# A change to a kernel

A Trainium2 kernel in raw Bass. Each change is traced through the code before it is run; then its result is given, and at the end why.

## The inputs

From the reference program:

~~~python
kernel_name = 'mk_recurrent_d4_jaxref_r8_f5cb34'
~~~

The reference program's inputs, by name, type and shape:

~~~text
L0_attn_X: float32 [2, 1024, 128]
L0_attn_Wq: float32 [2048, 128]
L0_attn_Wk: float32 [2048, 128]
L0_attn_Wv: float32 [2048, 128]
L0_attn_Wo: float32 [128, 2048]
L0_attn_lambda_q1: float32 [8, 128]
L0_attn_lambda_k1: float32 [8, 128]
L0_attn_lambda_q2: float32 [8, 128]
L0_attn_lambda_k2: float32 [8, 128]
L0_attn_rms_scale: float32 [256]
L0_ffn_w1_w: float32 [512, 128]
L0_ffn_w1_s: float32 [512]
L0_ffn_w2_w: float32 [512, 128]
L0_ffn_w2_s: float32 [512]
L0_ffn_h1_w: float32 [512, 512]
L0_ffn_h1_s: float32 [512]
L0_ffn_h2_w: float32 [512, 512]
L0_ffn_h2_s: float32 [512]
L0_ffn_w3_w: float32 [128, 512]
L0_ffn_w3_s: float32 [128]
L1_attn_W_qkv: float32 [384, 128]
L1_attn_W_o: float32 [128, 128]
L1_ffn_gate_w: float32 [8, 128]
L1_ffn_expert_w1: float32 [8, 128, 256]
L1_ffn_expert_w2: float32 [8, 256, 128]
L1_ffn_ln_gamma: float32 [128]
L1_ffn_ln_beta: float32 [128]
L2_attn_attn_circuit_params: float32 [16, 8]
L2_attn_ffn_circuit_params: float32 [16]
L2_attn_w1: float32 [512, 16]
L2_attn_b1: float32 [512]
L2_attn_w2: float32 [128, 512]
L2_attn_b2: float32 [128]
L2_attn_gamma1: float32 [128]
L2_attn_beta1: float32 [128]
L2_attn_gamma2: float32 [128]
L2_attn_beta2: float32 [128]
L2_ffn_gate_w: float32 [16, 128]
L2_ffn_Wg: float32 [16, 512, 128]
L2_ffn_Wu: float32 [16, 512, 128]
L2_ffn_Wd: float32 [16, 128, 512]
L2_ffn_Sg: float32 [256, 128]
L2_ffn_Su: float32 [256, 128]
L2_ffn_Sd: float32 [128, 256]
L3_attn_W1: float32 [128, 384]
L3_attn_b1: float32 [384]
L3_attn_W2: float32 [128, 128]
L3_attn_b2: float32 [128]
L3_ffn_kernel: float32 [128, 128]
L3_ffn_bias: float32 [128]
L3_ffn_a: float32 [128, 16]
L3_ffn_b: float32 [16, 128]
~~~

## The kernel

This version passes the check below. Parts that the changes do not touch are left out, as marked.

~~~python
import math
from contextlib import ExitStack
import numpy as np
import concourse.bass as bass
from concourse import mybir
F32 = mybir.dt.float32
F32R = mybir.dt.float32r
BF16 = mybir.dt.bfloat16
U32 = mybir.dt.uint32
I32 = mybir.dt.int32
ALU = mybir.AluOpType
ACT = mybir.ActivationFunctionType
AX = mybir.AxisListType
ADD, SUB, MUL, MAX, MIN = ALU.add, ALU.subtract, ALU.mult, ALU.max, ALU.min
T = 2048
# ... lines 16 to 23 left out
class Prog:
# ... lines 25 to 31 left out
    def op(self, e, fn, *after):
        t = Tok(e)
        self.q[e].append((fn, self._flat(after) + self.floor[e], t, False))
        self.floor[e] = []
        self.last[e] = t
        for d in self.q[e][-1][1]:
            d.used = True
        return t
# ... lines 40 to 62 left out
    def emit(self, nc, ctx):
        sems = {e: ctx.enter_context(nc.semaphore("s_" + e)) for e in self.ENGINES}
# ... lines 65 to 72 left out
        for e, d in self.dmas.items():
            for n, t in enumerate(d):
# ... lines 75 to 100 left out
        self.free = []
class Ring:
    def __init__(self, aps):
        self.slots = [Slot(a) for a in aps]
        self.n = 0
    def next(self):
        s = self.slots[self.n % len(self.slots)]
        self.n += 1
        return s
# ... lines 110 to 139 left out
def build(nc, A, out, dbg=None):
    P = Prog()
    ctx = ExitStack()
    with ctx:
        uses = {}
        def sb(name, shape, dt=F32, where=None):
            uses[name] = uses.get(name, 0) + 1
            if uses[name] > 1:
                name = f"{name}_{uses[name]}"
            return (where or ctx).enter_context(nc.sbuf_tensor(name, shape, dt))
        PS = ctx.enter_context(nc.psum_tensor("PS", [128, 8, 512], F32))
        def bank(b, n=1):
            return PS[:, b:b + n, :].rearrange("p b c -> p (b c)")
# ... lines 153 to 155 left out
        t_c = P.dma("sp", lambda e: e.dma_start(C[:, :], A["consts"][:, 0:ncol]))
        X = sb("X", [128, NT, 128])
        t_x = P.dma("sp", lambda e: e.dma_start(X[:, :, :], A["L0_attn_X"].rearrange("b (n p) d -> p (b n) d", p=128)))
        def cst(k, rows=slice(0, 128)):
# ... lines 160 to 167 left out
        XNT = sb("XNT", [128, T])
# ... lines 169 to 171 left out
        def dve(fn, *after):
            return P.op("dve", fn, *after)
# ... lines 174 to 179 left out
        def copy(e, o, i, *after):
            if e == "act":
                return P.op("act", lambda g: g.activation(o, i, ACT.Copy), *after)
            return P.op(e, lambda g: g.tensor_copy(o, i), *after)
        def tt(e, o, a, b, op, *after):
            return P.op(e, lambda g: g.tensor_tensor(o, a, b, op), *after)
        def ts(e, o, a, s1, s2, op0, op1, *after):
            if s2 is None:
                return P.op(e, lambda g: g.tensor_scalar(o, a, s1, None, op0), *after)
            return P.op(e, lambda g: g.tensor_scalar(o, a, s1, s2, op0, op1), *after)
# ... lines 190 to 194 left out
        def mm(o, l, r, start, stop, *after, skip=False):
            return P.op("pe", lambda g: g.matmul(o, l, r, start=start, stop=stop, skip_group_check=skip), *after)
# ... lines 197 to 203 left out
        def mm3(o, l, r, start, stop, *after):
            mm(o, l[0], r[0], start, False, *after)
            mm(o, l[0], r[1], False, False)
            return mm(o, l[1], r[0], False, stop)
# ... lines 208 to 210 left out
        def stats(src, mean, var, *after):
# ... lines 212 to 217 left out
            a2 = ts("dve", mean, mean, 0.5, None, MUL, None, a)
            b2 = tt("dve", d, d, d, MUL, b)
            b3 = ts("dve", d, d, 0.25, None, MUL, None, b2)
            return stt(var, var, 1.0 / 128, d, MUL, ADD, c, b3, a2)
        def norm(src, dst, *after):
# ... lines 223 to 225 left out
            return [ts("dve", dst[:, i, :], src[:, i, :], mean[:, i:i + 1], r[:, i:i + 1], SUB, MUL, b)
                    for i in range(NT)]
        def to_T(src, toks, banks, sink):
            ring = Ring([bank(b) for b in banks])
# ... lines 230 to 234 left out
        def layer0():
            with ExitStack() as L:
                H, S2 = 8, 1.0 / math.sqrt(128)
                LI = 0.8 - 0.6 * math.exp(-0.3)
                xh, xl = sb("xh", [128, T], F32R, L), sb("xl", [128, T], F32R, L)
                lam_q = XNT[:, :].rearrange("p (i n) -> p i n", i=2)
# ... lines 241 to 244 left out
                tl = [P.dma("sp", lambda e, i=i, n=n: e.dma_start(
                    lam[i], A[n].rearrange("(o h) d -> o (h d)", o=1).to_broadcast([128, 1024])))
                    for i, n in enumerate(("L0_attn_lambda_q1", "L0_attn_lambda_k1", "L0_attn_lambda_q2", "L0_attn_lambda_k2"))]
                tn = norm(X, XN, t_x)
                xt = []
                def sink(c, ps, t):
                    cs = slice(512 * c, 512 * c + 512)
                    r = split(ps, xh[:, cs], xl[:, cs], t)
# ... lines 253 to 260 left out
                t_lam = ts("dve", nlam, nlam, -LI, None, ADD, None, d)
                ST = sb("ST", [128, T], F32, L)
# ... lines 263 to 268 left out
        def attn0(K, H, S2, LI, xh, xl, xt, nlam, t_lam, ST):
# ... lines 270 to 276 left out
            E = [XNT[:, :].rearrange("p (j c) -> p j c", j=2), G[:, :, :].rearrange("p (j n) d -> p j (n d)", j=2)]
# ... lines 278 to 285 left out
            S = [Slot(bank(0, 2)), Slot(bank(2, 2))]
            TB = Ring([bank(4), bank(5)])
            OB = Slot(bank(6)[:, 0:256])
            PJ = Slot(bank(7))
# ... lines 290 to 293 left out
            t_r = P.dma("sp", lambda e: e.dma_start(rms[:, :], A["L0_attn_rms_scale"].rearrange("(c p) -> p c", p=128),
                                                    allow_slow_non_contiguous=True))
            rms_t = ts("dve", rms[:, :], rms[:, :], 1.0 - LI, None, MUL, None, t_r)
            units = [(b, h) for b in range(2) for h in range(H)]
            loads, wo_loads, wdone, wodone = {}, {}, {}, {}
            def load_w(u):
                h = units[u][1]
                loads[u] = [P.dma("sp", lambda e, n=n, i=i: e.dma_start(wraw[:, u % 2, i, :], A[n][:, h * 256:h * 256 + 256]),
                                  wdone.get(u - 2)) for i, n in enumerate(("WqT", "WkT", "WvT"))]
            def load_wo(u):
                h = units[u][1]
                wo_loads[u] = P.dma("sp", lambda e: e.dma_start(
                    woraw[:, u % 2, :, :], A["WoT"][h * 256:h * 256 + 256, :].rearrange("(c p) d -> p c d", p=128)), wodone.get(u - 2))
# ... lines 307 to 313 left out
            PB.slots = [PJ, TB.slots[0], TB.slots[1]]
# ... lines 315 to 323 left out
            def out_weights(u):
                wr = woraw[:, u % 2, :, :]
                c = [ts("pool", woraw[:, u % 2, c, :], woraw[:, u % 2, c, :], rms[:, c:c + 1], None, MUL, None, wo_loads[u], rms_t)
# ... lines 327 to 333 left out
            def project(u, wi, half, ck):
# ... lines 335 to 337 left out
                cs = slice(x0 + 512 * ck, x0 + 512 * ck + 512)
                ws = slice(128 * half, 128 * half + 128)
                t = mm3(s.ap, (wh[:, wi, ws], wl[:, wi, ws]), (xh[:, cs], xl[:, cs]), True, True, w_t[u], xt, s.free)
                o = slice(512 * ck, 512 * ck + 512)
# ... lines 342 to 350 left out
            def values(u, k2):
                x0 = 1024 * units[u][0]
                s = take()
                for kt in (2 * k2, 2 * k2 + 1):
                    cs = slice(x0 + 128 * kt, x0 + 128 * kt + 128)
                    t = mm3(s.ap[:, 256 * (kt % 2):256 * (kt % 2) + 256], (xh[:, cs], xl[:, cs]), (wh[:, 2, :], wl[:, 2, :]), True, True,
# ... lines 357 to 370 left out
            def scores(g, half, beside):
# ... lines 372 to 382 left out
                m = dve(lambda e: e.tensor_reduce(nm[:, half, i:i + 1], s.ap, AX.X, MAX, negate=True), t)
# ... lines 384 to 404 left out
            def turn(g, g4):
# ... lines 406 to 411 left out
                cs = slice(512 * g4, 512 * g4 + 512)
                hi, lo = dth[:, g % 2, cs], dtl[:, g % 2, cs]
# ... lines 414 to 419 left out
            def av(g, hf):
                u, i = divmod(g, 8)
                for kt in range(4 * hf, 4 * hf + 4):
                    cs = slice(128 * kt, 128 * kt + 128)
                    t = mm3(OB.ap, (dth[:, g % 2, cs], dtl[:, g % 2, cs]), (vh[:, kt, :], vl[:, kt, :]),
# ... lines 425 to 437 left out
            def factors(u):
                s1, a_, b_ = ss[:, u % 2, 0, :], sc[:, 3, :], sc[:, 4, :]
                a = tt("pool", a_, s1, s1, MUL, f_t[8 * u + 7])
                a = ts("pool", a_, a_, 1e-5, None, MUL, None, a)
                b = ts("pool", b_, sc[:, 9 + u % 2, :], 1.0 / 256, None, MUL, None, f_t[8 * u + 7])
# ... lines 443 to 448 left out
            def turn_out(u, i2):
# ... lines 450 to 458 left out
                at = slice(256 * (i2 % 2), 256 * (i2 % 2) + 256)
# ... lines 460 to 464 left out
            def out_proj(u, ck):
                b, h = units[u]
                cs = slice(0, 512)
                take()
                ot = [ot_t[u, 2 * ck], ot_t[u, 2 * ck + 1]]
                mm3(PJ.ap, (woh[:, 0, :], wol[:, 0, :]), (oth[:, 0, cs], otl[:, 0, cs]), True, False, wo_t[u], ot, PJ.free)
                t = mm3(PJ.ap, (woh[:, 1, :], wol[:, 1, :]), (oth[:, 1, cs], otl[:, 1, cs]), False, True)
# ... lines 472 to 545 left out
        def ffn0(K, xh, xl, ST):
# ... lines 547 to 553 left out
            def col(name, n):
                v = sb("c" + name, [128, n], F32, K)
                return v, P.dma("sp", lambda e: e.dma_start(v[:, :], A[name].rearrange("(c p) -> p c", p=128),
                                                            allow_slow_non_contiguous=True))
            (w1h, w1l), t1 = wload("w1", [128, 512], A["w1T"])
            (w2h, w2l), t2 = wload("w2", [128, 512], A["w2T"])
            (g1h, g1l), t3 = wload("g1", [128, 4, 512], A["h1T"].rearrange("(c p) n -> p c n", p=128))
            (g2h, g2l), t4 = wload("g2", [128, 4, 512], A["h2T"].rearrange("(c p) n -> p c n", p=128))
            (w3h, w3l), t5 = wload("w3", [128, 4, 128], A["w3T"].rearrange("(c p) n -> p c n", p=128))
# ... lines 563 to 570 left out
            R = Ring([bank(i) for i in range(8)])
# ... lines 572 to 574 left out
            for c in range(4):
                cs = slice(512 * c, 512 * c + 512)
# ... lines 577 to 584 left out
                for m in range(4):
                    ms = slice(128 * m, 128 * m + 128)
                    pa, pb_ = R.next(), R.next()
                    a = mm3(pa.ap, (w1h[:, ms], w1l[:, ms]), (xh[:, cs], xl[:, cs]), True, True, t1, pa.free)
                    bb = mm3(pb_.ap, (w2h[:, ms], w2l[:, ms]), (xh[:, cs], xl[:, cs]), True, True, t2, pb_.free)
                    tm = tmp.next()
                    s_ = fn(tm.ap, pa.ap, ACT.Silu, s1[:, m:m + 1], 0.0, a, d1, tm.free)
                    pa.free = [s_]
                    v = stt(tm.ap, pb_.ap, s2[:, m:m + 1], tm.ap, MUL, MUL, bb, s_, d2)
                    pb_.free = [v]
                    put(0, m, v, tm)
                for j, (gh, gl), sv, dd, tw in ((0, (g1h, g1l), s3, d3, t3), (1, (g2h, g2l), s4, d4, t4)):
                    hh, hl = hb[b][j]
                    for m in range(4):
                        ms = slice(128 * m, 128 * m + 128)
                        pa = R.next()
# ... lines 601 to 604 left out
                        s_ = fn(tm.ap, pa.ap, ACT.Gelu, sv[:, m:m + 1], 0.0, a, dd, tm.free)
                        pa.free = [s_]
                        put(j + 1, m, s_, tm)
                    hfree[b][j] = a
                hh, hl = hb[b][2]
                pa = R.next()
# ... lines 611 to 615 left out
                s_ = fn(g_.ap, pa.ap, ACT.Silu, s5[:, 0:1], 0.0, a, d5, g_.free)
                pa.free = [s_]
                p_ = tt("dve", ST[:, cs], ST[:, cs], g_.ap, MUL, s_)
                g_.free = [p_]
                pb_ = R.next()
# ... lines 621 to 626 left out
        def load(tile, src, *after, slow=False):
            return P.dma("sp", lambda e: e.dma_start(tile, src, allow_slow_non_contiguous=slow), *after)
        def bcast_rows(K, name, n):
            v = sb("b_" + name, [128, n], F32, K)
            return v[:, :], load(v[:, :], A[name].rearrange("(o n) -> o n", o=1).to_broadcast([128, n]))
        def prep(K, xh, xl):
            tn = norm(X, XN, t_x)
            xt, xf = [], []
            def sink(c, ps, t):
                cs = slice(512 * c, 512 * c + 512)
                w = copy("act", XNT[:, cs], ps, t)
                a = copy("act", xh[:, cs], ps, t)
                b = tt("dve", xl[:, cs], XNT[:, cs], f(xh[:, cs]), SUB, a, w)
                xt.extend([a, b])
                xf.append(w)
                return [w, a]
            to_T(XN, tn, (0, 1, 2, 3), sink)
            return xt, xf, tn
# ... lines 645 to 650 left out
        def wsplit2(K, name, shape, src, eng="pool"):
            raw = sb("r_" + name, shape, F32, K)
            hi, lo = sb("h_" + name, shape, F32R, K), sb("l_" + name, shape, F32R, K)
            d = load(raw[:], src)
# ... lines 655 to 657 left out
        def ffn1(xh, xl, xt, xf):
            with ExitStack() as K:
                gw = sb("gw", [128, 8], F32, K)
                t_g = load(gw[:, :], A["gate1T"])
                selb = sb("selb", [8, 1024], BF16, K)
                self_ = sb("self", [8, 1024], F32, K)
                t_s = copy("dve", selb[:, :], self_[:, :], load(self_[:, :], A["consts"][0:8, off["sel8"][0]:off["sel8"][1]]))
                lg, pr, oh, cd = [sb(n, [128, NT, 8], F32, K) for n in ("lg", "pr", "oh", "cd")]
                v = sb("v16", [128, 6, NT], F32, K)
                ohT = sb("ohT", [8, T], BF16, K)
# ... lines 668 to 671 left out
                xmh, xml = sb("xmh", [128, 2, T], F32R, K), sb("xml", [128, 2, T], F32R, K)
                tmp = Ring([sb(f"t1_{i}", [128, 512], F32, K)[:, :] for i in range(4)])
                hh = Ring([(sb(f"hh_{i}", [128, 512], F32R, K), sb(f"hl_{i}", [128, 512], F32R, K)) for i in range(4)])
                YS = sb("YS", [128, T], F32, K)
                YT = sb("YT", [128, NT, 128], F32, K)
                ps = bank(4)[:, 0:128].rearrange("p (n e) -> p n e", e=8)
                for i in range(NT):
                    t = mm(ps[:, i, :], XNT[:, 128 * i:128 * i + 128], gw[:, :], True, True, xf, t_g)
                a = dve(lambda g: g.tensor_reduce(v[:, 0, :], ps, AX.X, MAX), t)
# ... lines 681 to 685 left out
                a = dve(lambda g: g.tensor_reduce(v[:, 2, :], pr[:], AX.X, MAX), a)
                b = ts("dve", v[:, 3, :], v[:, 2, :], 1e-8, None, ADD, None, a)
# ... lines 688 to 692 left out
                a = dve(lambda g: g.tensor_reduce(v[:, 5, :], cd[:], AX.X, MAX), a)
                a = tt("dve", oh[:], cd[:], bc(v[:, 5, :], [128, NT, 8]), ALU.is_equal, a)
                tb = Ring([bank(5), bank(6)])
# ... lines 696 to 702 left out
                BC = Ring([bank(6), bank(7)])
                HP = Ring([bank(4), bank(5)])
                BC.slots[0].free = BC.slots[1].free = HP.slots[0].free = HP.slots[1].free = t_oh
# ... lines 706 to 708 left out
                def wload(e):
                    i = e % 2
                    d = [load(w1r[:, i, :], A["L1_ffn_expert_w1"][e], wfree[i]),
                         load(w2r[:, i, :, :], A["L1_ffn_expert_w2"][e].rearrange("(c p) d -> p c d", p=128), wfree[i])]
# ... lines 713 to 718 left out
                for e in range(8):
# ... lines 720 to 722 left out
                    for c in range(4):
                        cs = slice(512 * c, 512 * c + 512)
                        s = BC.next()
                        t = mm(s.ap, selb[:, 128 * e:128 * e + 128], ohT[:, cs], True, True, t_s, t_oh, s.free)
                        r1 = tt("dve", xmh[:, i, cs], f(xh[:, cs]), s.ap, MUL, t, xt, mfree[i])
                        r2 = tt("dve", xml[:, i, cs], f(xl[:, cs]), s.ap, MUL, t)
                        s.free = [r1, r2]
                        xm_t.append([r1, r2])
                    for c in range(4):
                        cs = slice(512 * c, 512 * c + 512)
                        for m in range(2):
                            s = HP.next()
                            ms = slice(128 * m, 128 * m + 128)
                            t = mm3(s.ap, (w1h[:, i, ms], w1l[:, i, ms]), (xmh[:, i, cs], xml[:, i, cs]), True, True, wts[e], xm_t[c], s.free)
# ... lines 737 to 750 left out
                t_y = [copy("act", YS[:, 512 * c:512 * c + 512], bank(c), last) for c in range(4)]
                tb = Ring([bank(4), bank(5), bank(6), bank(7)])
                r_all = []
                for c in range(4):
                    s = tb.next()
                    for j in range(4):
                        n = 4 * c + j
                        t = tr(s.ap[:, 128 * j:128 * j + 128], YS[:, 128 * n:128 * n + 128], t_y, mfree, BC.slots[0].free, BC.slots[1].free)
# ... lines 759 to 763 left out
        def down1(p, w2h, w2l, wts, wfree):
            e, c, m, hb, tk = p
            i = e % 2
            t = mm3(bank(c), (w2h[:, i, m, :], w2l[:, i, m, :]), (hb.ap[0][:, :], hb.ap[1][:, :]),
# ... lines 768 to 772 left out
        def attn_weights(K, E, kind):
# ... lines 774 to 781 left out
            R, WV, zr, b1r = early[:, 0:384], early[:, 384:512], early[:, 512:1024], early[:, 1024:1408]
            t_w = load(R, A["WqkvT"] if kind == 1 else A["L3_attn_W1"])
            t_wo = load(WO[:, :], A["W1oT"] if kind == 1 else A["L3_attn_W2"])
            if kind == 1:
                part = lambda w: R[:, 128 * w:128 * w + 128].rearrange("p (h d) -> p h d", h=16)
            else:
                part = lambda w: R[:, :].rearrange("p (h t d) -> p t h d", h=16, t=3)[:, w]
            t_z = pool(lambda g: g.memset(zr[:, :], 0.0))
            t_w4 = []
            t_wv = copy("pool", WV[:, :].rearrange("p (h d) -> p h d", h=16), part(2), t_w)
            for w in range(2):
# ... lines 793 to 796 left out
                t_w4 += [copy("pool", W4h[:, w, :, 3, :], z8, t_z), copy("pool", W4l[:, w, :, 3, :], z8, t_z)]
            m3 = cst("m3")
            a = [copy("pool", bq[:, 0, :], zr[:, 0:4], t_z),
                 copy("pool", bq[:, 1, :], m3[:, 2:3].to_broadcast([128, 4]))]
            t_b1 = b2r = t_b2 = None
            if kind == 3:
                t_b1 = load(b1r, A["L3_attn_b1"].rearrange("(o n) -> o n", o=1).to_broadcast([128, 384]))
                b2r, t_b2 = b2[:, :], load(b2[:, :], A["L3_attn_b2"].rearrange("(o n) -> o n", o=1).to_broadcast([128, 128]))
                b1v = A["L3_attn_b1"].rearrange("(q h t d) -> t h d q", q=4, h=4, t=3)
                a = [load(bq[32 * hh + 8 * g3:32 * hh + 8 * g3 + 8, w, :], b1v[w, hh], a, slow=True)
                     for w in range(2) for g3 in range(3) for hh in range(4)]
            t_b = [ts("pool", bm[:, w, :], bq[:, w, :], m3[:, w:w + 1], None, MUL, None, a) for w in range(2)]
            t_id = copy("pool", identb[:, :], ident)
            if kind == 1:
                t_mk = copy("pool", mk[:, :], cst("band"))
            else:
                t_mk = [copy("pool", mk[:, 0:128], cst("caus")), copy("pool", mk[:, 128:256], cst("causT"))]
            va = VA[:, 0:NT * 144].rearrange("p (n h c) -> p n h c", n=NT, c=9)
            t_1 = [pool(lambda g: g.memset(va[:, :, :, 8:9], 1.0)), pool(lambda g: g.memset(VA[:, NT * 144:], 0.0))]
            def values(xf):
                t_v = []
                for c in range(4):
                    B = bank(4 + c)
                    for j in range(4):
                        n = 4 * c + j
                        t = mm(B[:, 128 * j:128 * j + 128], XNT[:, 128 * n:128 * n + 128], WV[:, :], True, True, xf, t_wv)
                    o = va[:, 4 * c:4 * c + 4, :, 0:8]
                    i4 = B.rearrange("p (n h d) -> p n h d", n=4, h=16)
                    for j in range(4):
                        if kind == 3:
                            bv = b1r.rearrange("p (h t d) -> p t h d", t=3, d=8)[:, 2]
                            t_v.append(tt("dve", o[:, j], i4[:, j], bv, ADD, t, t_b1))
                        else:
                            t_v.append(copy("dve", o[:, j], i4[:, j], t))
                P.floor["pe"].extend(t_v)
            return (W4h, W4l, t_w4, WO, t_wo, b2r, t_b2, bq, bm, t_b, identb, t_id, mk, t_mk, VA, t_1), values
        def attn_small(kind, xh, xl, xt, xf, weights):
            W4h, W4l, t_w4, WO, t_wo, b2r, t_b2, bq, bm, t_b, identb, t_id, mk, t_mk, VA, t_1 = weights
            with ExitStack() as K:
                m3 = cst("m3")
                AO = XN
                W = 1024 if kind == 3 else 256
# ... lines 839 to 850 stand in the diff
                P2 = sb("P2", [128, 2, 4, 4], F32, K)
                AVS = Ring([sb(f"AVS{i}", [128, 512], F32, K)[:, :] for i in range(2)])
                SB = [Slot(bank(i)) for i in range(5)]
                RS, CS = Ring([]), Ring([])
                AVB = [Slot(bank(5)), Slot(bank(6))]
                MI = Slot(bank(7))
# ... lines 857 to 863 stand in the diff
                quads = [(b, q) for b in range(2) for q in range(4)]
                NH = 4 * len(quads)
                k_t, q_t, mt, ex_t, ets = {}, {}, {}, {}, {}
                def project(n, w, ck, MI=MI):
                    b, q = quads[n]
                    cs = slice(1024 * b + 512 * ck, 1024 * b + 512 * ck + 512)
                    o = slice(512 * ck, 512 * ck + 512)
                    wf = lambda x: x[:, w, 4 * q:4 * q + 4, :, :].rearrange("p h g c -> p (h g c)")
                    t = mm3(MI.ap, (wf(W4h), wf(W4l)), (xh[:, cs], xl[:, cs]), True, True, t_w4, xt, MI.free)
                    h_ = hm.next()
                    e1 = fn(h_.ap, MI.ap, ACT.Identity, m3[:, w:w + 1], bm[:, w, q:q + 1], t, t_b, h_.free)
                    MI.free = [e1]
                    if w:
                        ks = KS[n % 3]
                        e2 = stt(ks.ap[:, o], MI.ap, bq[:, w, q:q + 1], f(h_.ap), ADD, SUB, e1, ks.free)
                        MI.free.append(e2)
                        k_t.setdefault(n, []).append(e2)
                    else:
                        for hh in range(4):
                            s = QH[n % 3][hh]
                            r = slice(32 * hh, 32 * hh + 32)
                            e2 = stt(s.ap[r, o], MI.ap[r, :], bq[r, w, q:q + 1], f(h_.ap)[r, :], ADD, SUB, e1, s.free)
                            MI.free.append(e2)
                            q_t.setdefault((n, hh), []).append(e2)
                    h_.free = [e2]
                def rows(x):
                    n, hh = divmod(x, 4)
                    s, ks, M = QH[n % 3][hh], KS[n % 3], MM[n % 2]
                    col = slice(32 * hh + 24, 32 * hh + 25)
                    steps = []
                    after = [q_t[n, hh], k_t[n]]
                    def reduce(o, i, t):
                        return dve(lambda g: g.tensor_reduce(o, i, AX.X, MAX, negate=True), t, t_mm, mm_free[n % 2])
                    if kind == 3:
# ... lines 898 to 904 left out
                        for i, c0, c1, first in parts:
                            def step(i=i, c0=c0, c1=c1, first=first):
                                b_ = RS.next()
                                wd = max(c1 - c0, 256)
                                t = mm(b_.ap[:, 0:wd], s.ap[:, 128 * i:128 * i + 128], ks.ap[:, c0:c0 + wd], True, first, after, b_.free)
                                if not first:
                                    t = mm(b_.ap[:, c1 - c0 - 128:c1 - c0], identb[:, :], mk[:, 0:128], False, True, t_id, t_mk)
# ... lines 912 to 919 left out
                    else:
                        for i2 in range(4):
                            def step(i2=i2):
                                b_ = RS.next()
                                for i in (2 * i2, 2 * i2 + 1):
                                    r = rng(i)
                                    o = b_.ap[:, 256 * (i % 2):256 * (i % 2) + 256]
                                    mm(o, s.ap[:, 128 * i:128 * i + 128], ks.ap[:, r:r + 256], True, False, after, b_.free)
                                    u = r - 128 * i + 128
                                    t = mm(o, identb[:, :], mk[:, u:u + 256], False, True, t_id, t_mk)
# ... lines 930 to 934 left out
                def maxima(n, c):
# ... lines 936 to 938 left out
                    for hh in range(4):
                        r = slice(32 * hh, 32 * hh + 32)
                        o = QH[n % 3][hh].ap[r, 512 * c:512 * c + 512]
# ... lines 942 to 947 left out
                def cols(x):
                    n, hh = divmod(x, 4)
                    s, ks = QH[n % 3][hh], KS[n % 3]
                    et = ets[x] = ET.next()
# ... lines 952 to 954 left out
                    if kind == 3:
# ... lines 956 to 963 left out
                        for j, q0, q1 in parts:
                            def step(j=j, q0=q0, q1=q1):
# ... lines 966 to 969 left out
                                t = mm(c.ap[:, 0:wd], ks.ap[:, 128 * j:128 * j + 128], s.ap[:, q1 - wd:q1], True, not diag, after, c.free)
                                if diag:
                                    t = mm(c.ap[:, b0:b0 + 128], identb[:, :], mk[:, 128:256], False, True)
# ... lines 973 to 977 left out
                    else:
                        for j2 in range(4):
                            def step(j2=j2):
                                c = CS.next()
                                for j in (2 * j2, 2 * j2 + 1):
                                    r = rng(j)
                                    o = c.ap[:, 256 * (j % 2):256 * (j % 2) + 256]
                                    mm(o, ks.ap[:, 128 * j:128 * j + 128], s.ap[:, r:r + 256], True, False, after, c.free)
                                    u = r - 128 * j + 128
                                    t = mm(o, identb[:, :], mk[:, u:u + 256], False, True)
# ... lines 988 to 996 left out
                def avs(x):
# ... lines 998 to 1019 left out
                    for k_ in range(max(len(p_) for p_ in per)):
                        def step(k_=k_):
                            for g in range(4):
# ... lines 1023 to 1026 left out
                                r = slice(32 * g, 32 * g + 32)
                                t = P.op("pe", lambda e, j=j, e0=e0, e1=e1, c0=c0, c1=c1, first=first, last_=last_, v0=v0, r=r, g=g: e.matmul(
                                    bk.ap[r, c0:c1], VA[:, v0:v0 + 32], et.ap[:, j, e0:e1], start=first, stop=last_,
                                                                  skip_group_check=True, tile_position=(0, 32 * g)), ex_t[x], t_v, t_1, bk.free)
                            et.free = [t]
                            av_t[x] = t
                        steps.append(step)
                    if hh % 2:
                        def take_out():
                            s = AVS.next()
                            a = copy("act", s.ap, bk.ap, av_t[x], s.free)
                            bk.free = [a]
                            out_q.append((x, s, a))
                        steps.append(take_out)
                    return steps
                out_q = []
                ao = []
                def give_out():
                    x, s, a = out_q.pop(0)
                    n, hh = divmod(x, 4)
                    b, q = quads[n]
                    for j in range(4):
                        t = tr(MI.ap[:, 128 * j:128 * j + 128], s.ap[:, 128 * j:128 * j + 128], a, MI.free if j == 0 else None)
                    s.free = [t]
                    v4 = MI.ap.rearrange("p (h i c) -> p h i c", h=2, c=32)
                    r = dve(lambda g: g.reciprocal(rc[:, :, :], v4[:, :, :, 8:9].rearrange("p h i c -> p h (i c)")), t)
                    MI.free = []
                    for k_ in range(2):
                        h = 4 * q + hh - 1 + k_
                        MI.free.append(tt("dve", AO[:, 8 * b:8 * b + 8, 8 * h:8 * h + 8], v4[:, k_, :, 0:8], bc(rc[:, k_, :], [128, 8, 8]), MUL, r))
# ... lines 1057 to 1062 stand in the diff
                        RS.slots = SB[:]
                    elif x == 5:
                        RS.slots, CS.slots, RS.n, CS.n = SB[0:3], SB[3:5], 0, 0
                    elif x == NH:
                        CS.slots, CS.n = SB[:], 0
                    misc = []
                    if hh == 0 and 1 <= n <= len(quads):
                        misc += [lambda c=c: maxima(n - 1, c) for c in range(2)]
                    if n + 1 < len(quads) and hh in (1, 2):
                        misc += [lambda w=w: project(n + 1, w, hh - 1) for w in (1, 0)]
                    if out_q:
                        misc.append(give_out)
                    ra = rows(x) if x < NH else []
                    ca = cols(x - 5) if 0 <= x - 5 < NH else []
                    va_ = avs(x - 6) if 0 <= x - 6 < NH else []
                    for k_ in range(14):
                        if k_ < len(ra):
                            ra[k_]()
                        if k_ < len(va_):
                            va_[k_]()
                        if k_ < len(ca):
                            ca[k_]()
                        if k_ % 3 == 1 and misc:
                            misc.pop(0)()
                    if hh == 3 and x < NH:
                        rows_end[n] = mt[n][-1]
                while out_q:
                    give_out()
                aT = Ring([s.ap for s in AVS.slots])
                for a_, s_ in zip(aT.slots, AVS.slots):
                    a_.free = s_.free
                rg = Ring([bank(0), bank(1), bank(2), bank(3)])
                xd = []
                for s in rg.slots:
                    s.free = [b_.free for b_ in SB]
                where = {8 * b + tile_of(half, g): 8 * b + 4 * half + g for b in range(2) for half in range(2) for g in range(4)}
                for c in range(4):
                    s = rg.next()
                    for j in range(4):
                        t = tr(s.ap[:, 128 * j:128 * j + 128], AO[:, where[4 * c + j], :], ao, s.free if j == 0 else None)
                    at = aT.next()
                    a = copy("act", at.ap, s.ap, t, at.free)
                    s.free = [a]
                    s = rg.next()
                    for j in range(4):
                        t = mm(s.ap[:, 128 * j:128 * j + 128], at.ap[:, 128 * j:128 * j + 128], WO[:, :], True, True, a, t_wo, s.free if j == 0 else None)
                    at.free = [t]
                    o = scratch[:, 512 * (c % 2):512 * (c % 2) + 512].rearrange("p (j d) -> p j d", j=4)
                    sv = s.ap.rearrange("p (j d) -> p j d", j=4)
                    g_ = G[:, 4 * c:4 * c + 4, :]
                    if kind == 3:
                        a = tt("dve", o, sv, bc(b2r, [128, 128, 4]).rearrange("p d j -> p j d"), ADD, t, t_b2, xd[-2:-1])
                        s.free = [a]
                        a = tt("dve", o, o, g_, MUL, a)
                    else:
                        a = tt("dve", o, sv, g_, MUL, t, xd[-2:-1])
                        s.free = [a]
                    xd.append(tt("dve", X[:, 4 * c:4 * c + 4, :], X[:, 4 * c:4 * c + 4, :], o, ADD, a))
            P.barrier()
        def layer1():
            with ExitStack() as K:
                xh, xl = sb("xh", [128, T], F32R, K), sb("xl", [128, T], F32R, K)
                with ExitStack() as E:
                    weights, values = attn_weights(K, E, 1)
                    xt, xf, _ = prep(K, xh, xl)
                    values(xf)
                    ffn1(xh, xl, xt, xf)
                attn_small(1, xh, xl, xt, xf, weights)
# ... lines 1131 to 1139 stand in the diff
                B = bank(0)
                a = dve(lambda g: g.tensor_reduce(s8[:, 0:1], kw[:, :], AX.X, MAX, apply_absolute_value=True), t1)
                a = tr(B[0:1, 0:128], s8[:, 0:1], a)
                a = dve(lambda g: g.tensor_reduce(row[0:1, 0:1], B[0:1, 0:128], AX.X, MAX), a)
                a = mm(B[:, 128:129], cst("ones")[0:1, :], row[0:1, 0:1], True, True, a)
                a = ts("dve", s8[:, 1:2], B[:, 128:129], 1.0 / 7.0, None, MUL, None, a)
# ... lines 1146 to 1165 stand in the diff
                    fn(g_, g_, ACT.Silu, 1.0, 0.0, a)
            P.barrier()
        def layer3():
            with ExitStack() as K:
                xh, xl = sb("xh", [128, T], F32R, K), sb("xl", [128, T], F32R, K)
                with ExitStack() as E:
                    weights, values = attn_weights(K, E, 3)
                    xt, xf, _ = prep(K, xh, xl)
                    values(xf)
                    ffn3(xf)
                attn_small(3, xh, xl, xt, xf, weights)
        def cosine(v, k, n, half_pi, *after):
            c1 = float(np.float32(6.28125))
            c2 = float(np.float32(2 * math.pi - 6.28125))
            a = ts("dve", k, v, 1.0 / (2 * math.pi), 0.25, MUL, ADD, *after)
            a = ts("dve", k, k, RND, -RND, ADD, ADD, a)
            b = stt(v, k, -c1, v, MUL, ADD, a)
            b = stt(v, k, -c2, v, MUL, ADD, b)
            b = ts("dve", v, v, float(np.float32(1.570795)), float(np.float32(-4.712388)), MIN, MAX, b)
            return fn(v, v, ACT.Sin, 1.0, half_pi, b)
        def attn2(K, S):
            with ExitStack() as L:
                hp = sb("hp", [128, 1], F32, L)
                t_hp = dve(lambda g: g.memset(hp[:, :], float(np.float32(math.pi / 2))))
                gb = [bcast_rows(L, "L2_attn_" + n, 128) for n in ("gamma1", "beta1", "gamma2", "beta2")]
                w1 = sb("l2w1", [16, 512], F32, L)
                w2 = sb("l2w2", [128, 4, 128], F32, L)
                b1, b2 = sb("l2b1", [128, 4], F32, L), sb("l2b2", [128, 1], F32, L)
                tw = [load(w1[:, :], A["l2w1T"]), load(w2[:, :, :], A["l2w2T"].rearrange("(c p) n -> p c n", p=128)),
                      load(b1[:, :], A["L2_attn_b1"].rearrange("(c p) -> p c", p=128), slow=True),
                      load(b2[:, :], A["L2_attn_b2"].rearrange("(c p) -> p c", p=128), slow=True)]
                X1 = sb("X1", [128, NT, 128], F32, L)
                k = sb("kk", [128, T], F32, L)
                c = S[:, :, :].rearrange("p n d -> p (n d)")
                a = copy("pool", S[:, :, :], XN[:, :, :])
                a = cosine(c, k[:, :], T, hp[:, :], a, t_hp)
# ... lines 1202 to 1211 left out
                qT = sb("qT", [16, T], F32, L)
                R = Ring([bank(i) for i in range(8)])
# ... lines 1214 to 1217 left out
                for cc in range(4):
                    s = R.next()
# ... lines 1220 to 1224 left out
                    for m in range(4):
                        s = R.next()
                        t = mm(s.ap, w1[:, 128 * m:128 * m + 128], qT[:, 512 * cc:512 * cc + 512], True, True, z, tw, s.free)
# ... lines 1228 to 1230 left out
                    s = R.next()
                    for m in range(4):
                        t = mm(s.ap, w2[:, m, :], hT[0][:, m, :], m == 0, m == 3, hts, s.free if m == 0 else None)
# ... lines 1234 to 1237 left out
                    s = R.next()
# ... lines 1239 to 1247 left out
        def ranks(psum, m_b, beforeb, onesb, *after):
            mm(psum.rearrange("p t e -> p (t e)"), beforeb, m_b.rearrange("p t e -> p (t e)"), True, True, *after)
            for t0 in range(NT - 1):
                n = NT - 1 - t0
                src = bc(m_b[:, t0, :], [128, 16, n]).rearrange("p e n -> p n e")
                t = mm(psum[:, t0 + 1:, :], onesb, src, False, True, skip=True)
            return t
        def ffn2(K0, S, xf, tn):
            E = 16
            xd = nc.dram_tensor("xn_rows", [T, 128], F32, kind="Internal").ap()
            yd = nc.dram_tensor("y_rows", [T, 128], F32, kind="Internal").ap()
            t_xd = P.dma("sp", lambda e: e.dma_start(xd.rearrange("(n p) d -> p n d", p=128), XN[:, :, :]), tn)
            with ExitStack() as K:
# ... lines 1261 to 1264 left out
                t_g = load(gw[:, :], A["gate2T"])
                SC = sb("SC", [128, NT, 16], F32, K)
                v = sb("v2", [128, 2, NT], F32, K)
                B = bank(0)
                ps = B[:, 0:256].rearrange("p (n e) -> p n e", e=16)
                for i in range(NT):
                    t = mm(ps[:, i, :], XNT[:, 128 * i:128 * i + 128], gw[:, :], True, True, xf, t_g)
                a = dve(lambda g: g.tensor_reduce(v[:, 0, :], ps, AX.X, MAX), t)
# ... lines 1273 to 1279 left out
                for j in range(2):
                    t = tr(B[:, 256 + 128 * j:384 + 128 * j], scf[:, j, :], t_sc)
                s2f = S2[:, :, :].rearrange("p j t -> p (j t)")
                a = copy("dve", s2f, B[:, 256:512], t)
# ... lines 1284 to 1286 left out
                B1 = bank(1)
                b = dve(lambda g: g.memset(cur[:, :], 0))
                rd = None
                for bit in range(29, -1, -1):
                    b = ts("dve", cand[:, :], cur[:, :], 1 << bit, None, ALU.bitwise_or, None, b)
                    c_ = dve(lambda g: g.tensor_scalar(junk[:, :], s2f, f(cand[:, :]), 0.0, ALU.is_ge, ADD, accum_out=cnt[:, 0:1]), b, a)
                    t = mm(B1[:, 0:1], cst("same_e"), cnt[:, 0:1], True, True, c_)
                    d = ts("dve", dl[:, :], B1[:, 0:1], 256.0, float(1 << bit), ALU.is_ge, MUL, t)
# ... lines 1295 to 1299 left out
                g2 = ts("dve", eq, s2f, thr, None, ALU.is_equal, None, b)
                t = mm(B1[:, 0:1], cst("same_e"), cnt[:, 0:1], True, True, g1)
                need = ts("dve", cnt[:, 1:2], B1[:, 0:1], -1.0, 256.0, MUL, ADD, t)
# ... lines 1303 to 1306 left out
                def back(src, *after):
                    for j in range(2):
                        t = tr(B[:, 128 * j:128 * j + 128], src[:, j, :], *after)
                    return t
                t = back(EQ, g2)
                m1 = copy("dve", mb[:, :, :].rearrange("p t e -> p (t e)"), B[:, 0:256], t)
                r3 = bank(2)[:, 0:256].rearrange("p (t e) -> p t e", e=16)
# ... lines 1314 to 1316 left out
                for j in range(2):
                    t = tr(B[:, 256 + 128 * j:384 + 128 * j], rkf[:, j, :], a)
                rk2 = RK2[:, :, :].rearrange("p j t -> p (j t)")
                a = ts("dve", rk2, B[:, 256:512], cnt[:, 1:2], None, ALU.is_lt, None, t, need)
# ... lines 1321 to 1324 left out
                sv = B[:, 0:256].rearrange("p (t e) -> p t e", e=16)
# ... lines 1326 to 1329 left out
                t_rk = ts("dve", RK[:], RK[:], 999.0, None, ADD, None, a)
# ... lines 1331 to 1342 left out
                SP_ = Ring([bank(2), bank(3)])
                SP_.slots[0].free = [t_rk]
# ... lines 1345 to 1351 left out
                GU = Ring([bank(4), bank(5), bank(6)])
                TBk = Slot(bank(7))
                OUTB = Slot(bank(0))
# ... lines 1355 to 1357 left out
                def wload(e):
                    i = e % 3
                    wt[e] = [load(wg[:, i, :], A["WgT"][e], wfree[i]), load(wu[:, i, :], A["WuT"][e], wfree[i]),
                             load(wd[:, i, :].rearrange("p (c d) -> p c d", c=4), A["WdT"][e].rearrange("(c p) d -> p c d", p=128), wfree[i])]
                def pick(e):
                    oh = OH.next()
                    o_t = []
                    for t0 in range(NT):
                        o_t.append(ts("dve", oh.ap[:, t0, :], iob[:, :], RK[:, t0, e:e + 1], None, ALU.is_equal, None, t_rk, t_io, oh.free))
                    s = SP_.next()
                    for hf in range(2):
                        for t0 in range(NT):
                            t = mm(s.ap[:, 5 * hf:5 * hf + 5], oh.ap[:, t0, 128 * hf:128 * hf + 128], R5[:, t0, e, :], t0 == 0, t0 == NT - 1,
# ... lines 1371 to 1385 left out
                def expert(e, xg, gts, w_t):
# ... lines 1387 to 1395 left out
                    for m in range(4):
                        s = GU.next()
                        ms = slice(128 * m, 128 * m + 128)
                        mm(s.ap[:, 0:256], wg[:, i, ms], xt_.ap, True, True, a, wt[e], s.free)
                        t = mm(s.ap[:, 256:512], wu[:, i, ms], xt_.ap, True, True)
# ... lines 1401 to 1405 left out
                    for hf in range(2):
                        for m in range(4):
                            t = mm(OUTB.ap[:, 128 * hf:128 * hf + 128], ht.ap[:, m, 128 * hf:128 * hf + 128], wd[:, i, 128 * m:128 * m + 128],
# ... lines 1409 to 1432 left out
                tw = [load(sg[:, :], A["SgT"]), load(su[:, :], A["SuT"]), load(sd[:, :, :], A["SdT"].rearrange("(c p) d -> p c d", p=128))]
                R = Ring([bank(i) for i in range(8)])
                hb = Ring([sb(f"shb{i}", [128, 2, 512], F32, K) for i in range(2)])
                for c in range(4):
                    cs = slice(512 * c, 512 * c + 512)
                    h_ = hb.next()
                    h_t = []
                    for m in range(2):
                        ms = slice(128 * m, 128 * m + 128)
                        s1, s2 = R.next(), R.next()
                        t1 = mm(s1.ap, sg[:, ms], XNT[:, cs], True, True, tw, s1.free)
                        t2 = mm(s2.ap, su[:, ms], XNT[:, cs], True, True, s2.free)
                        g_ = fn(h_.ap[:, m, :], s1.ap, ACT.Gelu, 1.0, 0.0, t1, h_.free)
                        u = tt("dve", h_.ap[:, m, :], s2.ap, h_.ap[:, m, :], MUL, g_, t2)
                        s1.free, s2.free = [g_], [u]
                        h_t.append(u)
                    s = R.next()
                    for j in range(4):
                        for m in range(2):
                            t = mm(s.ap[:, 128 * j:128 * j + 128], h_.ap[:, m, 128 * j:128 * j + 128], sd[:, m, :], m == 0, m == 1,
# ... lines 1453 to 1458 left out
                    a = tt("dve", g_, g_, S[:, 4 * c:4 * c + 4, :], MUL, a)
                    tt("dve", X[:, 4 * c:4 * c + 4, :], X[:, 4 * c:4 * c + 4, :], g_, ADD, a)
            P.barrier()
        def layer2():
            with ExitStack() as K:
                S = sb("S2br", [128, NT, 128], F32, K)
                with ExitStack() as K2:
                    xh, xl = sb("xh", [128, T], F32R, K2), sb("xl", [128, T], F32R, K2)
                    _, xf, tn = prep(K2, xh, xl)
                P.barrier()
                attn2(K, S)
                ffn2(K, S, xf, tn)
        for n, L in enumerate((layer0, layer1, layer2, layer3)):
            if n not in LAYERS:
                continue
            L()
            if dbg is not None and n in dbg:
                td = P.dma("sp", lambda e, n=n: e.dma_start(dbg[n].rearrange("(n p) d -> p n d", p=128), X[:, :, :]))
                for q in P.floor.values():
                    q.append(td)
        end = P.dma("sp", lambda e: e.dma_start(out.rearrange("b (n p) d -> p (b n) d", p=128), X[:, :, :]))
        P.op("sp", lambda e: e.nop(), end, list(P.dmas.values()))
        P.emit(nc, ctx)
_NAMES = ["L0_attn_X", "L0_attn_lambda_q1", "L0_attn_lambda_k1", "L0_attn_lambda_q2", "L0_attn_lambda_k2",
          "L0_attn_rms_scale", "L0_ffn_w1_s", "L0_ffn_w2_s", "L0_ffn_h1_s", "L0_ffn_h2_s", "L0_ffn_w3_s",
          "L1_ffn_expert_w1", "L1_ffn_expert_w2", "L1_ffn_ln_gamma", "L1_ffn_ln_beta",
          "L2_attn_b1", "L2_attn_b2", "L2_attn_gamma1", "L2_attn_beta1", "L2_attn_gamma2", "L2_attn_beta2",
          "L3_attn_W1", "L3_attn_b1", "L3_attn_W2", "L3_attn_b2", "L3_ffn_kernel", "L3_ffn_bias", "L3_ffn_a", "L3_ffn_b"]
# ... lines 1487 to 1493 stand in the diff
    for n, s in _TURNED.items():
        arrays[n] = np.ascontiguousarray(np.swapaxes(np.asarray(inputs[s]), -1, -2))
    arrays["consts"] = make_consts()[1]
    return arrays
def kernel(**inputs):
    import concourse.bacc as _bacc
    from concourse.bass_utils import run_bass_kernel_spmd as _run
    nc = _bacc.Bacc("TRN2", target_bir_lowering=False, num_devices=1)
    arrays = layout(inputs)
    args = {n: nc.dram_tensor("in_" + n, a.shape, mybir.dt.from_np(a.dtype), kind="ExternalInput").ap()
            for n, a in arrays.items()}
    out = nc.dram_tensor("out_x", (2, 1024, 128), F32, kind="ExternalOutput").ap()
    build(nc, args, out)
    r = _run(nc, [{"in_" + n: a for n, a in arrays.items()}], core_ids=[0])
    return r.results[0]["out_x"]
~~~

## The check

Each version is built for the chip and then run in the instruction-level simulator with its race detector on. The run must end, and the outputs must be finite and agree with the reference within bounds. A version can fail by a data race, a semaphore race, a deadlock, NaN or inf, wrong values, a read of memory that it has not written, or a refusal by the build. The simulator fills memory that was never written with NaN and refuses most reads of bytes that still belong to an earlier tile.

## Change 1, to the kernel above

~~~diff
--- before.py
+++ after.py
@@ -839,12 +839,13 @@
                 ET = Ring([sb(f"ET{i}", [128, 8, W], F32, K) for i in range(2)])
                 scratch = ET.slots[1].ap[:, :, :].rearrange("p j w -> p (j w)")[:, 0:1024]
                 QH = [[Slot(sb(f"QH{i}", [128, 1024], F32R, K)) for i in range(4)] for _ in range(3)]
-                t_z = [P.op(e, lambda g, cs=cs: g.memset(XNT[:, cs], 0.0))
-                       for e, cs in (("dve", slice(0, 1024)), ("pool", slice(1024, T)))]
-                for n, s_ in enumerate(QH):
-                    for s in s_:
-                        s.free = [copy(e, s.ap[:, 512 * c:512 * c + 512], XNT[:, 0:512], t_z[0])
-                                  for c, e in enumerate(("act", "dve") if n == 0 else ("pool", "pool"))]
+                t_z = dve(lambda g: g.memset(scratch[:, 0:512], 0.0))
+                def clear(n, engines):
+                    for s in QH[n]:
+                        s.free = [copy(e, s.ap[:, 512 * c:512 * c + 512], scratch[:, 0:512], t_z) for c, e in enumerate(engines)]
+                        ET.slots[1].free += s.free
+                clear(0, ("act", "dve"))
+                clear(2, ("pool", "pool"))
                 KS = [Slot(sb(f"KS{i}", [128, 1024], F32R, K)) for i in range(3)]
                 hm = Ring([sb(f"hm{i}", [128, 512], F32R, K)[:, :] for i in range(2)])
                 rc = sb("rc", [128, 2, 8], F32, K)
@@ -857,7 +858,7 @@
                 scale = 1.0 / math.sqrt(8)
                 t_v = None
                 MM = [XNT[:, 1024 * i:1024 * i + 1024].rearrange("p (i c) -> p i c", i=8) for i in range(2)]
-                t_mm = [t_z, [s.free for s_ in QH for s in s_]]
+                t_mm = [dve(lambda g: g.memset(XNT[:, :], 0.0))]
                 mm_free = [None, None]
                 def rng(i):
                     return min(max(128 * i - 64, 0), 768)
@@ -1057,6 +1058,7 @@
                     ao.extend(MI.free)
                 for i, (w, ck) in enumerate(((1, 0), (0, 0), (1, 1), (0, 1))):
                     project(0, w, ck, SB[i])
+                clear(1, ("act", "act"))
                 for x in range(NH + 8):
                     n, hh = divmod(x, 4)
                     if x == 0:
@@ -1131,9 +1133,9 @@
         def ffn3(xf):
             with ExitStack() as K:
                 kw = sb("kw", [128, 128], F32, K)
-                la = sb("la", [128, 16], F32, K)
                 lb = sb("lb", [16, 128], F32, K)
-                t1, t2, t3 = load(kw[:, :], A["L3_ffn_kernel"]), load(la[:, :], A["L3_ffn_a"]), load(lb[:, :], A["L3_ffn_b"])
+                la = sb("la", [16, 128], F32, K)
+                t1, t2, t3 = load(kw[:, :], A["L3_ffn_kernel"]), load(la[:, :], A["aT"]), load(lb[:, :], A["L3_ffn_b"])
                 bias, tb = bcast_rows(K, "L3_ffn_bias", 128)
                 s8 = sb("s8", [128, 8], F32, K)
                 row = sb("row", [1, 128], F32, K)
@@ -1146,20 +1148,15 @@
                 b = dve(lambda g: g.reciprocal(s8[:, 2:3], s8[:, 1:2]), a)
                 b = ts("dve", kw[:, :], kw[:, :], s8[:, 2:3], RND, MUL, ADD, b)
                 b = ts("dve", kw[:, :], kw[:, :], -RND, 7.0, ADD, MIN, b)
-                t_k = ts("dve", kw[:, :], kw[:, :], -8.0, s8[:, 1:2], MAX, MUL, b)
-                zT = sb("zT", [16, T], F32, K)
+                b = ts("dve", kw[:, :], kw[:, :], -8.0, s8[:, 1:2], MAX, MUL, b)
+                a = mm(bank(5)[:, 0:128], la[:, :], lb[:, :], True, True, t2, t3)
+                t_k = tt("dve", kw[:, :], kw[:, :], bank(5)[:, 0:128], ADD, a, b)
                 R = Ring([bank(i) for i in range(1, 5)])
                 for c in range(4):
                     s = R.next()
-                    t = mm(s.ap[0:16, :], la[:, :], XNT[:, 512 * c:512 * c + 512], True, True, t2, xf, s.free)
-                    z = copy("act", zT[:, 512 * c:512 * c + 512], s.ap[0:16, :], t)
-                    s.free = [z]
-                    s = R.next()
                     for j in range(4):
                         n = 4 * c + j
-                        o = s.ap[:, 128 * j:128 * j + 128]
-                        mm(o, XNT[:, 128 * n:128 * n + 128], kw[:, :], True, False, t_k, s.free if j == 0 else None)
-                        t = mm(o, zT[:, 128 * n:128 * n + 128], lb[:, :], False, True, z, t3)
+                        t = mm(s.ap[:, 128 * j:128 * j + 128], XNT[:, 128 * n:128 * n + 128], kw[:, :], True, True, t_k, xf, s.free if j == 0 else None)
                     g_ = G[:, 4 * c:4 * c + 4, :]
                     a = tt("dve", g_, s.ap.rearrange("p (j d) -> p j d", j=4), bc(bias, [128, 128, 4]).rearrange("p d j -> p j d"), ADD, t, tb)
                     s.free = [a]
@@ -1487,7 +1484,7 @@
 _TURNED = {"WqT": "L0_attn_Wq", "WkT": "L0_attn_Wk", "WvT": "L0_attn_Wv", "WoT": "L0_attn_Wo",
            "w1T": "L0_ffn_w1_w", "w2T": "L0_ffn_w2_w", "h1T": "L0_ffn_h1_w", "h2T": "L0_ffn_h2_w", "w3T": "L0_ffn_w3_w",
            "WqkvT": "L1_attn_W_qkv", "W1oT": "L1_attn_W_o", "gate1T": "L1_ffn_gate_w",
-           "l2w1T": "L2_attn_w1", "l2w2T": "L2_attn_w2", "gate2T": "L2_ffn_gate_w",
+           "aT": "L3_ffn_a", "l2w1T": "L2_attn_w1", "l2w2T": "L2_attn_w2", "gate2T": "L2_ffn_gate_w",
            "WgT": "L2_ffn_Wg", "WuT": "L2_ffn_Wu", "WdT": "L2_ffn_Wd", "SgT": "L2_ffn_Sg", "SuT": "L2_ffn_Su", "SdT": "L2_ffn_Sd"}
 def layout(inputs):
     arrays = {n: np.ascontiguousarray(inputs[n]) for n in _NAMES}
~~~

### Trace

1. The hunks, in order.
 - Hunk 1 (`attn_small`): the zero source for the twelve `QH` tiles moves from `XNT` (dve and pool memsets) to `scratch[:, 0:512]`, a view into `ET.slots[1]`, zeroed on dve. `clear(0)` uses act and dve, `clear(2)` uses pool twice. Each copy token is also added to `ET.slots[1].free`.
 - Hunk 2: `t_mm` becomes one dve memset of all of `XNT`, which backs `MM`.
 - Hunk 3: `clear(1, ("act", "act"))` is issued after the four `project(0, ...)` calls.
 - Hunk 4 (`ffn3`): `la` goes from [128,16] to [16,128], loaded from `A["aT"]`.
 - Hunk 5: `zT` and its matmuls go. `la`.T @ `lb` goes to bank 5 columns 0:128 and is added to `kw`. The loop becomes one matmul per row tile, in banks 1 to 4.
 - Hunk 6: `_TURNED` gains `"aT": "L3_ffn_a"`.

2. Hunk 1, bytes read. Is every source byte written first? The memset covers `scratch[:, 0:512]`, and each copy reads exactly those 512 columns and waits on `t_z`. With c = 0 and 1 the destinations are 0:512 and 512:1024 of a [128,1024] tile. Four tiles times three sets get eight copies per set, 24 in all, so all `QH` columns are covered. The copy from F32 to F32R on act, dve and pool is the same operation as in the removed loop. On act it is an `activation` Copy, on pool an SBUF to SBUF `tensor_copy`; PSUM is not touched, so pool is legal.

3. Hunk 1, the source's own lifetime. Can `ET.slots[1]` be overwritten while a copy still reads zeros? `cols(x)` takes `ET.next()`: slot 0 for the first trip, slot 1 for the second, which is `cols(1)` at x = 6. `clear(1)` runs before the x loop, so by x = 6 `ET.slots[1].free` holds all 24 tokens. `+=` extends the ET slot's own list, made by `self.free = []` per slot, and leaves `s.free` unaliased. The writes of the exponentials into `et` are left out. They must already respect `et.free`, because `avs` sets `et.free = [t]` for the reuse of two ET buffers. That wait now also covers the pool and dve copies. The final use of `scratch` comes after the loop, behind the transposes of `AO`. AO's factors derive from matmuls that read slot 1 after it was rewritten, so that use is later still.

4. Hunk 1, previous owner of the ET bytes. `ET` is allocated at the start of `K`, possibly over ffn tiles, and the memset is now early. For layer 3, `ffn3` ends in `P.barrier()`, which is printed. The end of `ffn1` (759-763) is left out. The first operation on each engine takes that engine's `floor`: dve at `t_z`, pool at its first `QH[2]` copy, act at its first `QH[0]` copy. Every copy also waits on `t_z`, itself behind the dve floor. The new memset touches the same kind of reclaimed space as the `QH` copies did; nothing printed opposes the order.

5. Hunk 3, first use of `QH[1]`. `project(1, 0, 0)` and `project(1, 0, 1)` run at hh = 1 and 2, that is x = 1 and 2. Their `stt` into `s.ap[r, o]` waits on `s.free`, the two act copies of that tile. `rows(4)` starts at x = 4 and waits on `q_t[1, 0]`, so the rows outside `r` are zero by then, through the same `s.free`. For n = 0, `clear(0)` precedes `project(0)`; for n = 2, pool copies were queued first and `project(2)` waits on them. Does dropping those tokens from `t_mm` expose anything? They were there because the copies read `XNT`; no copy reads it now.

6. Deadlock on act. Its queue is: `clear(0)` copies, four `fn` evacuations from `project(0)`, eight `clear(1)` copies. The evacuations wait on PE matmuls, which need weights and `xt`, and on `hm` slots freed by dve `stt`. Those `stt` wait on `QH[0]` copies, which are ahead in both queues. The copies of `clear(1)` wait only on `t_z`. No cycle appears.

7. Hunk 2. `MM[0]` and `MM[1]` are the two halves of `XNT`, 2048 columns together, and the memset covers all of them. `reduce` waits on `t_mm` before it writes. The previous readers of `XNT`, the value and gate matmuls among them, lie before the same boundary as step 4; dve stood behind its floor at `t_z`. The dve memset follows `t_z` in that queue.

8. Hunk 6 and `la`. `L3_ffn_a` filled a [128,16] tile before, so `swapaxes(-1, -2)` makes [16,128], matching the new tile. `args` is built from every key of `arrays`, so `A["aT"]` exists. `L3_ffn_a` stays as an input with no reader, which is no memory access. Bytes drop: `zT` at 8 KiB per partition goes, `la` grows by 448 B.

9. Hunk 5, algebra and shapes. The Trainium skill's tensor engine page ("TensorE: Matmul & The Clock Gate") states that a matmul computes `lhsT.T @ rhs`. With `la` = a.T [16,128] and `lb` [16,128], the product is a @ b [128,128], in the row and column order of `kw`. The old result was XN·kw + (XN·a)·b; the new one is XN·(kw + a·b). It is added after quantisation and scaling (`-8.0, s8[:, 1:2], MAX, MUL`), so rounding to the grid is unaffected. All is fp32, so only rounding differs. `tt` has one PSUM and one SBUF input and waits on both `a` and the final `b`; the PSUM skill page's limit of one PSUM tensor input for VectorE is kept.

10. Bank 5 history. `values` wrote banks 4 to 7, and dve read them. `P.floor["pe"].extend(t_v)` makes the next PE instruction, `tr(B[0:1, 0:128], ...)`, wait for all those reads, and the bank 5 matmul follows in the PE queue. It has `start=True`, so stale bits do not matter. Nothing else uses bank 5 in `ffn3`.

11. Removed waits. The old loop had act copies `z` that ordered PE behind act. Bank 3 was last read in `prep` by `w` and then `a` (into `xh`), yet `xf` holds only `w`. Does the new c = 2 matmul in bank 3 race with `a` of chunk 3? That `a` is waited for by dve's `xl` subtraction. The `t_v` operations come later on dve, and PE waits on them through the floor; `t_k` on dve is also behind it. So `a` is complete. Banks 1 and 2 have earlier `a` copies, covered the same way. Bank 4 was read by dve in `values`, again `t_v`.

12. The loop, c = 0 to 3: banks 1, 2, 3, 4, four column ranges of 128 each, each matmul `True, True`. All wait on `t_k` and `xf`, and dve reads after the last `t`. No slot is reused, so `s.free` stays empty at each first use. Each opening `start` clears bits only, and no group stays open across another. `t2` and `t3` are now waited on by the single a·b matmul, and `t1` by the absolute maximum.

13. Weighing. The riskiest new access is the zero source living in `ET.slots[1]` across three engines; it closes with `ET.slots[1].free += s.free` before x = 6. The second is the loss of the `z` ordering on bank 3, closed by `P.floor["pe"].extend(t_v)`. The residue is the unseen end of `ffn1` and the unseen wait on `et.free`. The forecast is a pass.

Verdict before the run: it passes the check (chance of passing: 88 in 100).

### Result

The version passed the check.

## Why change 1 passed

A near version failed with a data race:

~~~text
PsumBankConflict: PSUM bank conflict (core 0): DVE READ(PS) and the earlier PE WRITE(PS) both use PSUM bank 0, partitions 0-31, and nothing orders them: the earlier instruction is PE instruction #10938 and engine DVE is only synchronized with PE instructions through #10937.
Prior Instruction I-13260 :  PE Matmult wait:S[s_dma_sp4]>=144 out=[dt.float32@PS_set+256:[[4096, 128], [1, 128]]] in=[dt.float32@lb_set:[[128, 16], [1, 128]], dt.float32@la_set:[[128, 16], [1, 128]]] start_tensor_calc=True stop_tensor_calc=True tile_size=(32, 128) tile_position=(0, 0)  update:S[s_pe]++1
[cut]
~~~

From that version to this one:

~~~diff
--- before.py
+++ after.py
@@ -1150,6 +1150,6 @@
                 b = ts("dve", kw[:, :], kw[:, :], -RND, 7.0, ADD, MIN, b)
                 b = ts("dve", kw[:, :], kw[:, :], -8.0, s8[:, 1:2], MAX, MUL, b)
-                a = mm(B[:, 256:384], la[:, :], lb[:, :], True, True, t2, t3)
-                t_k = tt("dve", kw[:, :], kw[:, :], B[:, 256:384], ADD, a, b)
+                a = mm(bank(5)[:, 0:128], la[:, :], lb[:, :], True, True, t2, t3)
+                t_k = tt("dve", kw[:, :], kw[:, :], bank(5)[:, 0:128], ADD, a, b)
                 R = Ring([bank(i) for i in range(1, 5)])
                 for c in range(4):
~~~

The place most likely to break is the new a·b matmul. It waits only on `t2, t3`, so PE can start it right after the broadcast matmul into `B[:, 128:129]`. DVE may then still be reading bank 0 in `ts("dve", s8[:, 1:2], B[:, 128:129], 1.0 / 7.0, ...)`.

What keeps this version right is `a = mm(bank(5)[:, 0:128], la[:, :], lb[:, :], True, True, t2, t3)`. DVE last read bank 5 in `values`, and `P.floor["pe"].extend(t_v)` puts those reads before the next PE instruction. The add into `kw` waits on `a` and `b`.

The near version wrote `B[:, 256:384]`, in bank 0. Its message shows PE #10938, with `lb_set` and `la_set` as operands, and DVE synchronized only through #10937. The DVE reader is not named. It is likely the `ts` above, which waits on the matmul just before. Disjoint columns do not help: the rule, from the message and the PSUM skill page, is that two engines must not touch one bank and 32-partition quadrant at the same time.

The zero source in `scratch` is held by `ET.slots[1].free += s.free`, provided that the left-out writer honours `et.free`.

On a chip. No chip run of this version is shown, and a pass in the simulator leaves that open.

The trace in hindsight. Step 10 decided it: the PE floor covers the earlier reads of bank 5, and "Nothing else uses bank 5 in `ffn3`" holds for the printed lines. It did not name the bank 0 read that the bank choice avoids, and step 13 ranked the zero source and the bank 3 ordering above it. Step 3 rested on left-out `et.free` waits, and step 4 on the left-out end of `ffn1`; the pass settles both for the simulator only. Recounted: 12 `QH` tiles give 24 copies, `cols(1)` runs at x = 6, and `la` grows by 512 - 64 = 448 B.

To carry over. When a matmul is added that waits only on its loads, list the other engines' accesses to its whole PSUM bank that may still be in flight, disjoint columns included, and find the wait that orders each one.
